# A change to a kernel

A Trainium2 kernel in raw Bass. Each change is traced through the code before it is run; then its result is given, and at the end why.

## The inputs

The reference program's inputs, by name, type and shape:

~~~text
L0_attn_x: float32 [4, 2048, 256]
L0_attn_sin: float32 [1369, 16]
L0_attn_cos: float32 [1369, 16]
L0_attn_w_qkv: float32 [256, 768]
L0_attn_b_qkv: float32 [768]
L0_attn_w_proj: float32 [256, 256]
L0_attn_b_proj: float32 [256]
L0_ffn_w_gate: float32 [704, 256]
L0_ffn_w_up: float32 [704, 256]
L0_ffn_w_down: float32 [256, 704]
~~~

## The kernel

This version passes the check below. Parts that the changes do not touch are left out, as marked.

~~~python
from contextlib import ExitStack
import concourse.bass as bass
from concourse import mybir
F32 = mybir.dt.float32
BF16 = mybir.dt.bfloat16
F32R = mybir.dt.float32r
I32 = mybir.dt.int32
ALU = mybir.AluOpType
ACT = mybir.ActivationFunctionType
AX = mybir.AxisListType
P = 128
B, N, C = 4, 2048, 256
H, DH = 16, 16
HALF = DH // 2
G = B * H
ROPE = 1369
PRE = N - ROPE
FF = 704
FH = FF // 2
BLK = 16
CT = C // P
CHUNK = 512
CHUNKS = N // CHUNK
NCH = B * CHUNKS
KT = N // P
TILES = B * KT
SCALE = 0.25
EPS = 1e-5
PARTS = 2
STACK = 3 * DH
MROWS = 3
ROWS = MROWS + STACK
SROW = 64
UNROLL = 4
FK = [(0, 128), (128, 128), (256, FH - 256)]
FULL, LESS = (0, 1, 3, 4), (2, 5)
BELOW = 1.0 + 2.0 ** -22
ROUND = 1.5 * 2.0 ** 22
EXPONENT = 0x7F800000
POWER_BITS, TO_ROUND = 0x40800000, 0x0B400000
TILES_S = KT * CHUNKS
PAIRS = TILES_S // 2
S_BANKS, T_BANKS, O_BANK = 4, 3, 7
W_STEPS = (0, 3, 5)
AHEAD = 20
M_AFTER = 51
VAR_STEPS = 6
LN_STEPS = 6
class Turn:
    def __init__(self, eng, i):
        self.eng, self.i, self.products = eng, i, {}
    def __mul__(self, k):
        if k not in self.products:
            self.products[k] = self.eng.snap(self.i * k)
        return self.products[k]
class At:
    def __init__(self, i, c):
        self.i, self.c, self.u = i, c, c % UNROLL
    def times(self, k, plus=0):
        return self.i * (UNROLL * k) + (self.c * k + plus)
    def back(self, steps):
        return At(self.i, self.c - steps)
    def static(self, c):
        return isinstance(self.i, int) and self.c == c
    def quad(self, k, plus=0):
        return self.i * k + (self.c // UNROLL * k + plus)
def wait_after(eng, sem, value):
    if not isinstance(value, int) or value > 0:
        eng.wait_ge(sem, value)
def run_straight(total, stages):
    for s in range(total + max(lag for lag, _ in stages)):
        for lag, fn in stages:
            if 0 <= s - lag < total:
                fn(At(0, s - lag))
def t_place(g, i):
    return 1 + g * (TILES_S + 1) + i + (i > M_AFTER)
def m_place(g):
    return 0 if g == 0 else 1 + (g - 1) * (TILES_S + 1) + M_AFTER + 1
def t_bank(place):
    return S_BANKS + place % T_BANKS
def norm_group(n, alone):
    if n.u != 3:
        return None
    if alone:
        return (n.back(-8), slice(4, 8)) if isinstance(n.i, int) and n.c >= TILES - 8 else None
    return n, slice(0, 8 if n.c >= 8 else 4)
def each_head(fn):
    for g in range(G):
        fn(At(0, g))
def layer_kernel(nc, x, xT, sinT, cosT, w_qk, w_v, b_qk, b_v, w_proj, b_proj, w_gate, w_up, w_down, eye, out):
    nc.disable_value_cache = True
    ctx = ExitStack()
    with ctx:
        def sb(name, shape, dt=F32):
            return ctx.enter_context(nc.sbuf_tensor(name, shape, dt))
        def sem(name):
            return ctx.enter_context(nc.semaphore(name))
        qk_dram = nc.dram_tensor("qk_parts", (B, 4, PARTS, 2, 8, HALF, N), F32, kind="Internal").ap()
        qk_heads = qk_dram.rearrange("b (m k) j s h d t -> (b m) k j s h d t", k=2)
        att_dram = nc.dram_tensor("att", (G, DH + 1, N), F32, kind="Internal").ap()
        inv_dram = nc.dram_tensor("inverse_sums", (G, N), F32, kind="Internal").ap()
        ps = ctx.enter_context(nc.psum_tensor("ps", [P, 8, 512], F32))
        ident = sb("ident", [P, P])
        ident16 = sb("ident16", [P, P], BF16)
        v_all = sb("v_all", [P, B * H * KT * DH])
        wgT = sb("wgT", [P, CT, FF])
        wuT = sb("wuT", [P, CT, FF])
        wdT = sb("wdT", [P, 6, C])
        wp = sb("wp", [P, CT, C])
        bp_bc = sb("bp_bc", [P, C])
# ... lines 111 to 118 left out
        def carve(start=0):
            at = [start]
            def take(words, pattern=None, dt=F32, **dims):
                a = arena[:, at[0]:at[0] + words]
                at[0] += words
                assert at[0] <= arena_words
                if dt != F32:
                    a = a.bitcast(dt)
                return a.rearrange(pattern, **dims) if pattern else a
            return take
        take = carve()
# ... lines 130 to 140 left out
        WIDTHS = (6 * C, 6 * C, 2 * FF)
# ... lines 142 to 149 left out
        take = carve(phase_a_end)
# ... lines 151 to 154 left out
        take = carve(m_rows_start)
        m_rows = [take(P)[0:MROWS * KT] for _ in range(2)]
        take = carve()
        pt = [take(N) for _ in range(2)]
        vs = [take(KT * 32, "p (t d) -> p t d", t=KT) for _ in range(2)]
        ost = [take(CHUNK) for _ in range(2)]
        sum_t = [take(KT) for _ in range(4)]
        at_r = [take(CT * P, "p (c t) -> p c t", c=CT) for _ in range(4)]
        sm_r = [take(CT * P, "p (c t) -> p c t", c=CT) for _ in range(4)]
        xr_r = [take(C) for _ in range(4)]
        y_r = [take(C) for _ in range(4)]
        x1_r = [take(C) for _ in range(4)]
        xh_r = [take(C) for _ in range(4)]
        xm_r = [take(C) for _ in range(2)]
        xhT_r = [take(C, "p (c t) -> p c t", c=CT) for _ in range(2)]
# ... lines 170 to 174 left out
        XB, HB = slice(0, C // BLK), slice(C // BLK, C // BLK + FF // BLK)
# ... lines 176 to 180 left out
        wffn_in = [sem(f"wffn_in{i}") for i in range(3)]
        xt_in = [sem(f"xt_in{i}") for i in range(2)]
        s_in = [sem(f"s_in{i}") for i in range(2)]
        t_in = [sem(f"t_in{i}") for i in range(2)]
        m_in = [sem(f"m_in{i}") for i in range(2)]
        sum_in = [sem(f"sum_in{i}") for i in range(4)]
        c_in = [sem(f"c_in{i}") for i in range(4)]
        parts_out = [sem(f"parts_out{i}") for i in range(2)]
        o_store = [sem(f"o_store{i}") for i in range(2)]
        inv_out = [sem(f"inv_out{i}") for i in range(4)]
        out_st = [sem(f"out_st{i}") for i in range(4)]
        w_pad, filled, w_step, w_quant, prep = (sem(n) for n in ("w_pad", "filled", "w_step", "w_quant", "prep"))
        wt_psum, wt_out, b_const, bias_psum, bias_done = (sem(n) for n in (
            "wt_psum", "wt_out", "b_const", "bias_psum", "bias_done"))
        qk_psum, qk_out, v_psum, v_out = (sem(n) for n in ("qk_psum", "qk_out", "v_psum", "v_out"))
        rot_ready, rotsin, t1_done, qr_done, hi_done, parts_ready = (sem(n) for n in (
            "rot_ready", "rotsin", "t1_done", "qr_done", "hi_done", "parts_ready"))
        s_psum, s_done, neg_max, m_step, m_split = (sem(n) for n in ("s_psum", "s_done", "neg_max", "m_step", "m_split"))
        mt_psum, mt_out, t_psum, p_ready = (sem(n) for n in ("mt_psum", "mt_out", "t_psum", "p_ready"))
        pv_step, v_staged, o_out, inverted = (sem(n) for n in ("pv_step", "v_staged", "o_out", "inverted"))
        att_n, xb_done, proj_psum, y_done, y_step = (sem(n) for n in (
            "att_n", "xb_done", "proj_psum", "y_done", "y_step"))
        var_step, std_done, ln_step, x1_done = (sem(n) for n in ("var_step", "std_done", "ln_step", "x1_done"))
        q_max, q_small, x_scaled, h_scaled, x_power, h_power, xq_step = (sem(n) for n in (
            "q_max", "q_small", "x_scaled", "h_scaled", "x_power", "h_power", "xq_step"))
        xr_step, xh_done, xhT_psum, xhT_out = (sem(n) for n in ("xr_step", "xh_done", "xhT_psum", "xhT_out"))
        gu_psum, e_done, h_done = (sem(n) for n in ("gu_psum", "e_done", "h_done"))
        hq_step, hr_step, hq_done, hT_psum, hT_out, dn_psum = (sem(n) for n in (
# ... lines 209 to 212 left out
        LEFT = FF - 5 * P
        block = ctx.enter_context(nc.Block())
        @block.sync
        def _(sp):
            def load_rows(dst, src, loaded):
                sp.dma_start(dst[:, 0:5, :], src[0:5 * P, :].rearrange("(r p) c -> p r c", p=P)).then_inc(loaded, 16)
                sp.dma_start(dst[0:LEFT, 5, :], src[5 * P:FF, :]).then_inc(loaded, 16)
            def load_x(n):
                wait_after(sp, v_psum, n.times(2, -2))
                sp.dma_start(xt[n.u % 2], xT.rearrange("(c p) t -> p c t", p=P)[:, :, bass.ds(n.times(CHUNK), CHUNK)]
                             ).then_inc(xt_in[n.u % 2], 16)
# ... lines 224 to 240 left out
            def load_rows_of(row, slot, bm, h8, loaded):
                heads = qk_heads[bm]
                q_rows, k_rows = (t[:, :].bitcast(F32) for t in (qst[slot], kst[slot]))
                sp.dma_start(k_rows[row:row + DH, :], heads[1, 0, :, h8]).then_inc(loaded, 16)
                sp.dma_start(k_rows[row + DH:row + 3 * DH, :], heads[1, 0:2, :, h8]).then_inc(loaded, 16)
                sp.dma_start(q_rows[row:row + 2 * DH, :], heads[0, 0:2, :, h8]).then_inc(loaded, 16)
                sp.dma_start(q_rows[row + 2 * DH:row + 3 * DH, :], heads[0, 0, :, h8]).then_inc(loaded, 16)
            def load_s(bm, h8):
                load_rows_of(SROW, h8 % 2, bm, h8, s_in[h8 % 2])
            def load_t(bm, h8):
                load_rows_of(MROWS, h8 % 2, bm, h8, t_in[h8 % 2])
            def store_parts(n):
                sp.wait_ge(parts_ready, n.times(1, 1))
                dst = qk_dram[n.quad(1)].rearrange("m j s h d t -> j (s h d) m t")
                for j, part in enumerate((hi[n.c % 2], qx[n.c % 3])):
                    sp.dma_start(dst[j, :, :, n.u * CHUNK:(n.u + 1) * CHUNK], part).then_inc(parts_out[n.c % 2], 16)
            def load_later_x(n):
                if not n.static(0) and not n.static(1):
                    load_x(n)
            def load_first_stack(n):
                if n.static(NCH - 3):
                    for p in range(2):
                        sp.wait_ge(parts_out[p], 16 * PARTS * CHUNKS // 2)
                    load_s(0, 0)
                    load_t(0, 0)
                    load_s(0, 1)
# ... lines 267 to 269 left out
            def load_maxima(g):
                sp.wait_ge(mt_out, g + 1)
                for j in range(MROWS):
                    sp.dma_start(qst[g % 2][j:j + 1, :].bitcast(F32),
                                 m_rows[g % 2][j * KT:(j + 1) * KT, :]).then_inc(m_in[g % 2], 16)
            load_maxima(0)
            def head(bm, c):
                g = bm * 8 + c if isinstance(bm, int) else G // 2
                g1, g2, g3, bm_t, bm_s = (k if isinstance(bm, int) else sp.snap(k) for k in (
                    bm * 8 + (c - 1), bm * 8 + (c - 2), bm * 8 + (c - 3), bm + (c + 1) // 8, bm + (c + 2) // 8))
                if g < G - 1:
                    if g >= 1:
                        sp.wait_ge(t_psum, bm * (8 * TILES_S) + c * TILES_S)
                    load_t(bm_t, (c + 1) % 8)
                if g < G - 2:
                    sp.wait_ge(s_psum, bm * (8 * PAIRS) + (c + 1) * PAIRS)
                    load_s(bm_s, (c + 2) % 8)
                if 1 <= g <= G:
                    sp.wait_ge(o_out, bm * 8 + c)
                    for qb in range(CHUNKS):
                        sp.dma_start(att_dram[g1, :, qb * CHUNK:(qb + 1) * CHUNK],
                                     ost[(c - 1) % 2][32 * qb:32 * qb + DH + 1, :]).then_inc(o_store[(c - 1) % 2], 16)
                if 2 <= g <= G + 1:
                    if g >= 6:
                        sp.wait_ge(inv_out[(c - 2) % 4], bm * 32 + 16 * ((c - 6) // 4 + 1))
                    sp.wait_ge(o_store[c % 2], bm * (64 * CHUNKS) + 16 * CHUNKS * ((c - 2) // 2 + 2))
                    sp.dma_start(sum_t[(c - 2) % 4], att_dram[g2, DH, :].rearrange("(p t) -> p t", p=P)
                                 ).then_inc(sum_in[(c - 2) % 4], 16)
                if g >= 3:
                    sp.wait_ge(inverted, bm * 8 + (c - 2))
                    sp.dma_start(inv_dram[g3].rearrange("(p t) -> p t", p=P), sum_t[(c - 3) % 4]
                                 ).then_inc(inv_out[(c - 3) % 4], 16)
                if g < G - 1:
                    load_maxima(g + 1)
            for c in range(8):
                head(0, c)
            for bm in range(1, G // 8 - 1):
                for c in range(8):
                    head(bm, c)
            for c in range(8):
                head(G // 8 - 1, c)
            att_v = att_dram.rearrange("(b g) r t -> b g r t", b=B)
            inv_v = inv_dram.rearrange("(b g) t -> b g t", b=B)
            def load_tile(b, q, c):
                if b or q:
                    sp.wait_ge(y_done, b * KT + q * 4 + (c - 3))
                for ct in range(CT):
                    heads, tokens = slice(ct * 8, ct * 8 + 8), bass.ds(q * (4 * P) + c * P, P)
                    sp.dma_start(at_r[c][:, ct], att_v[b, heads, 0:DH, tokens]).then_inc(c_in[c], 16)
                    sp.dma_start(sm_r[c][:, ct], inv_v[b, heads, tokens].unsqueeze(1).broadcast_to([8, DH, P])
                                 ).then_inc(c_in[c], 16)
                sp.dma_start(xr_r[c], x[bass.ds(b * N + q * (4 * P) + c * P, P), :]).then_inc(c_in[c], 16)
            for c in range(4):
                load_tile(0, 0, c)
            for c in range(3):
                head(G // 8, c)
            for p in range(2):
                sp.wait_ge(o_store[p], 16 * CHUNKS * (G // 2 + 1))
            for p in range(4):
                sp.wait_ge(inv_out[p], 16 * G // 4)
            for tile in range(4, TILES):
                load_tile(tile // KT, tile % KT // 4, tile % 4)
        @block.tensor
        def _(pe):
            def transpose_weights(w):
                pe.wait_ge(ident_in, 16)
                pe.wait_ge(w_quant, 2 * w + 2)
                if w < 2:
                    groups = [(ct, r) for ct in range(CT) for r in ((0, 4), (4, 6))]
                else:
                    groups = [(hf, r) for hf in range(2) for r in range(CT)]
                for k, (a, r) in enumerate(groups):
                    n = 4 * w + k
                    wait_after(pe, wt_out, n - 1)
                    if w < 2:
                        for j in range(*r):
                            rows = min(P, FF - j * P)
                            mm = nc.tensor.transpose(ps[:, 6 + n % 2, (j - r[0]) * P:(j - r[0]) * P + rows],
                                                     (wg_n, wu_n)[w][0:rows, j, a * P:a * P + P], ident[0:rows, 0:rows])
                    else:
                        for j, (f0, nf) in enumerate(FK):
                            mm = nc.tensor.transpose(ps[0:nf, 6 + n % 2, j * P:j * P + P],
                                                     wd_n[:, r, a * FH + f0:a * FH + f0 + nf], ident[:, :])
                    mm.then_inc(wt_psum, 1)
# ... lines 354 to 385 left out
            def s_tile(g, i):
                pair = i // 2
                if i == 0:
                    pe.wait_ge(s_in[g.u % 2], g.quad(128, 64 * (g.u // 2 + 1)))
                if i % 2 == 0 and not (g.static(0) and pair < 2):
                    pe.wait_ge(s_done, g.times(PAIRS, pair - 1))
                qt, kc = i // CHUNKS, i % CHUNKS
                q, k = qst[g.u % 2], kst[g.u % 2]
                mm = nc.tensor.matmul(ps[:, i % S_BANKS, :], q[SROW:SROW + STACK, qt * P:(qt + 1) * P],
                                      k[SROW:SROW + STACK, kc * CHUNK:(kc + 1) * CHUNK], start=True, stop=True)
                if i % 2:
                    mm.then_inc(s_psum, 1)
            def t_bank_free(place):
# ... lines 399 to 404 left out
                if back == 0 or i == M_AFTER + 1:
                    pe.wait_ge(mt_out, 1 if back == 0 else g + 2)
                else:
                    pe.wait_ge(p_ready, g * TILES_S + i - (i > M_AFTER) + 1)
            def m_tile(g):
                pe.wait_ge(m_split, g + 1)
                t_bank_free(m_place(g))
                nc.tensor.transpose(ps[0:MROWS * KT, t_bank(m_place(g)), 0:P // 2].bitcast(BF16),
                                    mp[g % 2].rearrange("p j q -> p (j q)"), ident16[:, :]).then_inc(mt_psum, 1)
            def t_tile(g, kb, qb):
                i = kb * CHUNKS + qb
                if i == 0:
                    pe.wait_ge(t_in[g.u % 2], g.quad(128, 64 * (g.u // 2 + 1)))
                    pe.wait_ge(m_in[g.c % 2], 16 * MROWS * (g.c // 2 + 1))
                t_bank_free(t_place(g.c, i))
                nc.tensor.matmul(ps[:, t_bank(t_place(g.c, i)), :], kst[g.u % 2][0:ROWS, kb * P:(kb + 1) * P],
                                 qst[g.u % 2][0:ROWS, qb * CHUNK:(qb + 1) * CHUNK],
                                 start=True, stop=True).then_inc(t_psum, 1)
            def pv(g, kb):
                if kb == 0:
                    pe.wait_ge(v_staged, g.times(1, 1))
                    wait_after(pe, o_out, g.times(1))
                pe.wait_ge(p_ready, g.times(TILES_S, CHUNKS * (kb + 1)))
                for qb in range(CHUNKS):
                    mm = nc.tensor.matmul(ps[32 * qb:32 * qb + 32, O_BANK, :], vs[g.u % 2][:, kb, :],
                                          pt[kb % 2][:, qb * CHUNK:(qb + 1) * CHUNK],
                                          start=(kb == 0), stop=(kb == KT - 1))
                mm.then_inc(pv_step, 1)
            def head(g):
                nxt, after = g.back(-1), g.back(-2)
                for kb in range(KT):
                    for qb in range(CHUNKS):
                        i = kb * CHUNKS + qb + AHEAD
                        if i < TILES_S and not g.static(G - 1):
                            s_tile(nxt, i)
                        elif i >= TILES_S and not g.static(G - 1) and not g.static(G - 2):
                            s_tile(after, i - TILES_S)
                        t_tile(g, kb, qb)
                        if kb * CHUNKS + qb == M_AFTER and not g.static(G - 1):
                            m_tile(g.c + 1)
                    if kb:
                        pv(g, kb - 1)
                    elif not g.static(0):
                        pv(g.back(1), KT - 1)
            for i in range(TILES_S):
                s_tile(At(0, 0), i)
            for i in range(AHEAD):
                s_tile(At(0, 1), i)
                if i == 7:
                    m_tile(0)
            pe.wait_ge(b_const, 2)
            pe.wait_ge(v_out, 2 * NCH)
            pe.wait_ge(bias_done, 1)
            each_head(head)
            pv(At(0, G - 1), KT - 1)
            pe.wait_ge(o_out, G)
            pe.wait_ge(s_done, G * PAIRS)
            def proj(n):
                pe.wait_ge(att_n, n.times(1, 1))
                wait_after(pe, y_done, n.times(1))
                for ct in range(CT):
                    mm = nc.tensor.matmul(ps[:, 0, 0:C], at_r[n.u][:, ct], wp[:, ct], start=(ct == 0), stop=(ct == CT - 1))
                mm.then_inc(proj_psum, 1)
            def xT_tile(n):
                pe.wait_ge(xh_done, n.times(1, 1))
                wait_after(pe, xhT_out, n.times(1))
                wait_after(pe, hT_out, n.times(2, -4))
                for ct in range(CT):
                    mm = nc.tensor.transpose(ps[:, 1, C + ct * P:C + (ct + 1) * P],
                                             xh_r[n.u][:, ct * P:(ct + 1) * P], ident[:, :])
                mm.then_inc(xhT_psum, 1)
            def hT_tile(n):
                pe.wait_ge(hq_done, n.times(2, 2))
# ... lines 478 to 525 left out
            def v_out_of_psum(n):
                for v in range(2):
                    k0 = n.u * 4 + 2 * v
                    dst = v_all[:, bass.ds(n.quad(H * KT * DH), H * KT * DH)].rearrange("p (h t d) -> p t h d", h=H, t=KT)
                    nc.scalar.activation(dst[:, k0:k0 + 2], ps[:, 4 + v, :].rearrange("p (t h d) -> p t h d", t=2, h=H),
                                         ACT.Copy).then_inc(v_out, 1)
# ... lines 532 to 550 left out
            def maxima(g):
                act.wait_ge(mt_psum, g + 1)
                if g >= 2:
                    act.wait_ge(m_in[g % 2], 16 * MROWS * (g // 2))
                nc.scalar.activation(m_rows[g % 2], ps[0:MROWS * KT, t_bank(m_place(g)), 0:P // 2].bitcast(BF16), ACT.Copy
                                     ).then_inc(mt_out, 1)
            def out_of_psum(g):
                act.wait_ge(pv_step, g.times(KT, KT))
                act.wait_ge(o_store[g.u % 2], g.quad(32 * CHUNKS, 16 * CHUNKS * (g.u // 2 + 1)))
                nc.scalar.activation(ost[g.u % 2], ps[:, O_BANK, :], ACT.Copy).then_inc(o_out, 1)
            def head(g):
                for kb in range(KT):
                    wait_after(act, pv_step, g.times(KT, kb - 1))
                    for qb in range(CHUNKS):
                        i = kb * CHUNKS + qb
                        act.wait_ge(t_psum, g.times(TILES_S, i + 1))
                        nc.scalar.activation(pt[kb % 2][:, qb * CHUNK:(qb + 1) * CHUNK],
                                             ps[:, t_bank(t_place(g.c, i)), :], ACT.Exp).then_inc(p_ready, 1)
                        if not g.static(0) and kb == 1 and qb == 0:
                            out_of_psum(g.back(1))
                        if i == M_AFTER and not g.static(G - 1):
                            maxima(g.c + 1)
# ... lines 573 to 575 left out
            def norm1(n):
                act.wait_ge(ln_step, n.quad(LN_STEPS, LN_STEPS))
                wait_after(act, y2_done, n.times(1, -3))
                nc.scalar.activation(x1_r[n.u], y_r[n.u], ACT.Identity, bias=shift[:, n.u:n.u + 1],
                                     scale=rstd[:, n.u:n.u + 1]).then_inc(x1_done, 1)
            def norm2(n):
                act.wait_ge(ln_step, n.quad(LN_STEPS, 3 * LN_STEPS))
                wait_after(act, out_st[n.u], n.quad(16))
                nc.scalar.activation(o_r[n.u], y2_r[n.u], ACT.Identity, bias=shift[:, 4 + n.u:5 + n.u],
                                     scale=rstd[:, 4 + n.u:5 + n.u]).then_inc(o_done, 1)
            def store_out(n):
                act.wait_ge(o_done, n.times(1, 1))
                act.dma_start(out[bass.ds(n.times(P), P), :], o_r[n.u]).then_inc(out_st[n.u], 16)
            def xT_out(n):
                act.wait_ge(xhT_psum, n.times(1, 1))
                wait_after(act, gu_psum, n.times(2, -2))
                nc.scalar.activation(xhT_r[n.u % 2], ps[:, 1, C:2 * C].rearrange("p (c t) -> p c t", c=CT),
                                     ACT.Copy).then_inc(xhT_out, 1)
# ... lines 594 to 602 left out
            def silu(n):
                wait_after(act, h_done, n.times(2, -2))
                for hf in range(2):
                    act.wait_ge(gu_psum, n.times(2, hf + 1))
                    nc.scalar.activation(e_r[n.u % 2][:, hf * FH:(hf + 1) * FH], ps[:, 2 + 2 * hf, 0:FH], ACT.Silu
                                         ).then_inc(e_done, 1)
            def deviation(n, alone):
                if group := norm_group(n, alone):
                    e, cols = group
                    act.wait_ge(var_step, e.quad(VAR_STEPS, VAR_STEPS))
                    nc.scalar.activation(std[:, cols], var[:, cols], ACT.Sqrt).then_inc(std_done, 1)
# ... lines 614 to 619 left out
        def _(dve):
            def quantise(jobs):
                def v(a):
                    return a.rearrange("p (b e) -> p b e", e=BLK)
                def bc(a, blocks):
                    return a.unsqueeze(2).broadcast_to([P, blocks, BLK])
# ... lines 626 to 646 left out
            def quantise_weights(w):
                if w == 0:
                    dve.wait_ge(w_pad, 1)
                wait_after(dve, w_quant, 2 * w)
                dve.wait_ge(wffn_in[w], 32 if w < 2 else 16)
                quantise([(w_nat[w], w_nat[w], w_m[:, 0:WIDTHS[w]], w_am[w], w_sc[w], w_inv[w], w_step,
                           lambda k: 8 * w + k, WIDTHS[w] // BLK)])
# ... lines 654 to 665 left out
            def times_cos(n):
                x = qx[n.c % 3]
                dve.wait_ge(rot_ready, n.times(2, 2))
                nc.vector.tensor_tensor(x, x, cos_t[:, n.u * CHUNK:(n.u + 1) * CHUNK].unsqueeze(1)
                                        .broadcast_to([P, 4, CHUNK]), ALU.mult).then_inc(t1_done, 1)
# ... lines 671 to 679 left out
            def later_weights(n):
                for w in (1, 2):
                    if n.static(W_STEPS[w]):
                        quantise_weights(w)
# ... lines 684 to 698 left out
            def invert_sums(g):
                dve.wait_ge(sum_in[g.u], g.quad(16, 16))
                nc.vector.reciprocal(sum_t[g.u], sum_t[g.u]).then_inc(inverted, 1)
# ... lines 702 to 727 left out
            def inverse_std(n, alone):
# ... lines 729 to 733 left out
                def link(k, ins):
                    ins.then_inc(ln_step, 1)
                    dve.wait_ge(ln_step, e.quad(LN_STEPS, k))
                dve.wait_ge(std_done, e.quad(1, 1))
                if cols.start == 0:
                    wait_after(dve, x1_done, e.times(1, -3))
                if cols.stop == 8:
                    wait_after(dve, o_done, e.back(8).times(1, -3))
                link(1, nc.vector.reciprocal(sd, sd))
                link(2, nc.vector.tensor_tensor(t, sd, sd, ALU.mult))
                link(3, nc.vector.tensor_tensor(t, t, var[:, cols], ALU.mult))
                link(4, nc.vector.tensor_scalar(t, t, -0.5, 1.5, ALU.mult, ALU.add))
                link(5, nc.vector.tensor_tensor(r, sd, t, ALU.mult))
                nc.vector.scalar_tensor_tensor(out=shift[:, cols], in0=sums[:, cols], scalar=-0.5, in1=r,
                                               op0=ALU.mult, op1=ALU.mult).then_inc(ln_step, 1)
            def residual1(n):
                dve.wait_ge(proj_psum, n.times(1, 1))
                dve.wait_ge(xb_done, n.times(1, 1))
                wait_after(dve, x1_done, n.times(1, -3))
                nc.vector.tensor_tensor(y_r[n.u], ps[:, 0, 0:C], xr_r[n.u], ALU.add).then_inc(y_done, 1)
                dve.wait_ge(y_done, n.times(1, 1))
                nc.vector.bn_stats(bn[:, n.u], y_r[n.u]).then_inc(y_step, 1)
            def residual2(n):
                dve.wait_ge(dn_psum, n.times(1, 1))
                wait_after(dve, o_done, n.times(1, -3))
                nc.vector.tensor_tensor(y2_r[n.u], ps[:, 7, 0:C], x1_r[n.u], ALU.add).then_inc(y2_done, 1)
                dve.wait_ge(y2_done, n.times(1, 1))
                nc.vector.bn_stats(bn[:, 4 + n.u], y2_r[n.u]).then_inc(y2_step, 1)
            def blocks(a):
                return a.rearrange("p (b e) -> p b e", e=BLK)
            def over(small, cols):
                return small[:, cols].unsqueeze(2).broadcast_to([P, cols.stop - cols.start, BLK])
            def scales(p, cols, turn):
                nc.vector.tensor_scalar(q_inv[p][:, cols], q_am[p][:, cols], BELOW / 6.0, 1e-12 * BELOW, ALU.mult, ALU.max
                                        ).then_inc(q_small, 1)
                nc.vector.tensor_scalar(q_sc[p][:, cols], q_am[p][:, cols], 1.0 / 6.0, 1e-12, ALU.mult, ALU.max
                                        ).then_inc(q_small, 1)
                dve.wait_ge(q_small, turn.times(3, 1))
                nc.vector.reciprocal(q_inv[p][:, cols], q_inv[p][:, cols]).then_inc(q_small, 1)
                dve.wait_ge(q_small, turn.times(3, 3))
            def largest_x(n):
                dve.wait_ge(x1_done, n.times(1, 1))
                wait_after(dve, xhT_psum, n.times(1, -3))
                wait_after(dve, xh_done, n.times(1, -1))
                nc.vector.tensor_reduce(q_am[n.u % 2][:, XB], blocks(x1_r[n.u]), AX.X, ALU.max, apply_absolute_value=True
                                        ).then_inc(q_max, 1)
            def largest_h(n):
                wait_after(dve, hq_done, n.times(2, -2))
                dve.wait_ge(h_done, n.times(2, 2))
                nc.vector.tensor_reduce(q_am[n.u % 2][:, HB], blocks(hh_r[n.u]), AX.X, ALU.max, apply_absolute_value=True
                                        ).then_inc(q_max, 1)
            def scale_x(n):
                nc.vector.tensor_tensor(blocks(xh_r[n.u]), blocks(x1_r[n.u]), over(q_inv[n.u % 2], XB), ALU.mult
                                        ).then_inc(x_scaled, 1)
            def scale_h(n):
                nc.vector.tensor_tensor(blocks(hh_r[n.u]), blocks(hh_r[n.u]), over(q_inv[n.u % 2], HB), ALU.mult
                                        ).then_inc(h_scaled, 1)
            def powers_x(n):
                dve.wait_ge(x_scaled, n.times(1, 1))
                nc.vector.tensor_scalar(xm_r[n.u % 2].bitcast(I32), xh_r[n.u].bitcast(I32), POWER_BITS, TO_ROUND,
                                        ALU.bitwise_and, ALU.bitwise_xor).then_inc(x_power, 1)
            def powers_h(n):
                dve.wait_ge(h_scaled, n.times(1, 1))
                nc.vector.tensor_scalar(hm_r[n.u % 2].bitcast(I32), hh_r[n.u].bitcast(I32), POWER_BITS, TO_ROUND,
                                        ALU.bitwise_and, ALU.bitwise_xor).then_inc(h_power, 1)
            def round_x(n):
                dve.wait_ge(x_power, n.times(1, 1))
                nc.vector.scalar_tensor_tensor(out=xh_r[n.u], in0=xm_r[n.u % 2], scalar=ROUND, in1=xh_r[n.u],
                                               op0=ALU.max, op1=ALU.add).then_inc(xq_step, 1)
            def round_h(n):
                dve.wait_ge(h_power, n.times(1, 1))
                nc.vector.scalar_tensor_tensor(out=hh_r[n.u], in0=hm_r[n.u % 2], scalar=ROUND, in1=hh_r[n.u],
                                               op0=ALU.max, op1=ALU.add).then_inc(hq_step, 1)
            def quantise_xh(n):
                p, h = n.u % 2, n.back(2)
# ... lines 809 to 816 left out
                largest_h(h)
                dve.wait_ge(q_max, n.times(2, 0))
                scales(p, slice(0, HB.stop), n)
                scale_x(n)
                scale_h(h)
                powers_x(n)
                powers_h(h)
                round_x(n)
                round_h(h)
            def quantise_last_h(n):
                if n.static(TILES - 2) or n.static(TILES - 1):
                    largest_h(n)
                    dve.wait_ge(q_max, n.c + TILES + 1)
                    scales(n.u % 2, HB, n.back(-2))
                    scale_h(n)
                    powers_h(n)
                    round_h(n)
            def silu_up(n):
                wait_after(dve, hT_psum, n.times(2, -6))
                for hf in range(2):
                    cols = slice(hf * FH, (hf + 1) * FH)
                    dve.wait_ge(e_done, n.times(2, hf + 1))
                    nc.vector.tensor_tensor(hh_r[n.u][:, cols], ps[:, 3 + 2 * hf, 0:FH], e_r[n.u % 2][:, cols],
                                            ALU.mult).then_inc(h_done, 1)
            run_straight(TILES, [
                (3, lambda n: inverse_std(n, False)), (11, lambda n: inverse_std(n, True)),
# ... lines 843 to 845 left out
        def _(pool):
            nc.gpsimd.memset(wg_n[LEFT:P, 5, :], 0.0)
            nc.gpsimd.memset(wu_n[LEFT:P, 5, :], 0.0).then_inc(w_pad, 1)
            def round_weights(w):
                pool.wait_ge(w_step, 8 * w + 8)
                v, sc = w_nat[w].rearrange("p (b e) -> p b e", e=BLK), w_sc[w].unsqueeze(2)
                nc.gpsimd.tensor_tensor(w_nat[w], w_nat[w], w_m[:, 0:WIDTHS[w]], ALU.subtract).then_inc(w_quant, 1)
                pool.wait_ge(w_quant, 2 * w + 1)
                nc.gpsimd.tensor_tensor(v, v, sc.broadcast_to([P, WIDTHS[w] // BLK, BLK]), ALU.mult).then_inc(w_quant, 1)
            round_weights(0)
            pool.wait_ge(prep, 4)
            def times_sin(n):
                p = n.u % 2
                pool.wait_ge(rot_ready, n.times(2, 2))
                nc.gpsimd.tensor_tensor(rot[p], rot[p], sin_t[:, n.u * CHUNK:(n.u + 1) * CHUNK].unsqueeze(1)
                                        .broadcast_to([P, 4, CHUNK]), ALU.mult).then_inc(rotsin, 1)
            def low_part(n):
                x = qx[n.c % 3]
                pool.wait_ge(hi_done, n.times(1, 1))
                nc.gpsimd.tensor_tensor(x, x, hi[n.u % 2], ALU.subtract).then_inc(parts_ready, 1)
            def later_weights(n):
                for w in (1, 2):
                    if n.static(W_STEPS[w]):
                        round_weights(w)
            run_straight(NCH, [(0, times_sin), (1, low_part), (0, later_weights)])
            pool.wait_ge(parts_ready, NCH)
            for p in range(2):
                pool.wait_ge(parts_out[p], 16 * PARTS * NCH // 2)
            for s in range(2):
                mm = nc.gpsimd.memset(kst[s][0:MROWS, :].bitcast(F32), 1.0)
            mm.then_inc(b_const, 1)
            pool.wait_ge(b_const, 1)
            nc.gpsimd.memset(ones[:, :], 1.0)
            for p in range(2):
                nc.gpsimd.memset(vs[p][:, :, DH + 1:], 0.0)
                mm = nc.gpsimd.memset(vs[p][:, :, DH:DH + 1], 1.0)
            mm.then_inc(b_const, 1)
            pool.wait_ge(v_out, 2 * NCH)
            pool.wait_ge(b_const, 2)
            def stage_v(g):
                nc.gpsimd.tensor_copy(vs[g.u % 2][:, :, 0:DH], v_all[:, bass.ds(g.times(KT * DH), KT * DH)]
                                      .rearrange("p (t d) -> p t d", t=KT)).then_inc(v_staged, 1)
            def split_maxima(g):
                p, first = g.u % 2, 3 * g.c
                pool.wait_ge(neg_max, g.c + 1)
                nc.gpsimd.tensor_tensor(mp[p][:, 0], nm[p], ones[:, :], ALU.mult).then_inc(m_step, 1)
                pool.wait_ge(m_step, first + 1)
                nc.gpsimd.tensor_tensor(res[p], nm[p], mp[p][:, 0], ALU.subtract).then_inc(m_step, 1)
                pool.wait_ge(m_step, first + 2)
                nc.gpsimd.tensor_tensor(mp[p][:, 1], res[p], ones[:, :], ALU.mult).then_inc(m_step, 1)
                pool.wait_ge(m_step, first + 3)
                nc.gpsimd.tensor_tensor(mp[p][:, 2], res[p], mp[p][:, 1], ALU.subtract).then_inc(m_split, 1)
                stage_v(g)
            each_head(split_maxima)
            pool.wait_ge(bias_done, 1)
            pool.wait_ge(pv_step, G * KT)
            def normalise(n):
                pool.wait_ge(c_in[n.u], n.quad(80, 80))
                nc.gpsimd.tensor_tensor(at_r[n.u], at_r[n.u], sm_r[n.u], ALU.mult).then_inc(att_n, 1)
                nc.gpsimd.tensor_tensor(xr_r[n.u], xr_r[n.u], bp_bc[:, :], ALU.add).then_inc(xb_done, 1)
            def rounded(t, m, sc, step, at, done, blocks):
                v = t.rearrange("p (b e) -> p b e", e=BLK)
                nc.gpsimd.tensor_scalar(m, m, ROUND, None, ALU.max).then_inc(step, 1)
                pool.wait_ge(step, at[0])
                nc.gpsimd.tensor_tensor(t, t, m, ALU.subtract).then_inc(step, 1)
                pool.wait_ge(step, at[1])
                nc.gpsimd.tensor_tensor(v, v, sc.unsqueeze(2).broadcast_to([P, blocks, BLK]), ALU.mult).then_inc(done, 1)
            def round_x(n):
                pool.wait_ge(xq_step, n.times(1, 1))
                rounded(xh_r[n.u], xm_r[n.u % 2], q_sc[n.u % 2][:, XB], xr_step, [n.times(2, k) for k in (1, 2)], xh_done, C // BLK)
            def round_h(n):
                p, nb = n.u % 2, FH // BLK
                for hf in range(2):
                    cols = slice(hf * FH, (hf + 1) * FH)
                    pool.wait_ge(hq_step, n.times(1, 1))
                    rounded(hh_r[n.u][:, cols], hm_r[p][:, cols], q_sc[p][:, HB.start + hf * nb:HB.start + (hf + 1) * nb], hr_step,
                            [n.times(4, 2 * hf + k) for k in (1, 2)], hq_done, nb)
            run_straight(TILES, [(1, normalise), (6, round_x), (8, round_h)])
def kernel(**inputs):
    import numpy as np
    import concourse.bacc as bacc
    from concourse.bass_utils import run_bass_kernel_spmd
    a = {k.removeprefix("L0_"): np.asarray(v) for k, v in inputs.items()}
    x, w, b = a["attn_x"], a["attn_w_qkv"], a["attn_b_qkv"]
    def halves_first(t):
        rows = t.shape[0]
        return t.reshape(rows, 2, 2, 8, 2, HALF).transpose(0, 2, 1, 4, 3, 5).reshape(rows, 2 * C)
    arrays = {
        "x": x.reshape(B * N, C),
        "xT": x.reshape(B * N, C).T,
        "sinT": a["attn_sin"].T,
        "cosT": a["attn_cos"].T,
        "w_qk": halves_first(w[:, 0:2 * C]),
        "w_v": w[:, 2 * C:],
        "b_qk": halves_first(b[None, 0:2 * C]).reshape(4, P).T,
        "b_v": b[2 * C:].reshape(CT, P).T,
        "w_proj": a["attn_w_proj"],
        "b_proj": a["attn_b_proj"],
        "w_gate": a["ffn_w_gate"],
        "w_up": a["ffn_w_up"],
        "w_down": a["ffn_w_down"],
        "eye": np.eye(P, dtype=np.float32),
    }
    arrays = {k: np.ascontiguousarray(v) for k, v in arrays.items()}
    nc = bacc.Bacc("TRN2", target_bir_lowering=False, num_devices=1)
    args = [nc.dram_tensor(f"in_{k}", v.shape, mybir.dt.from_np(v.dtype), kind="ExternalInput").ap()
            for k, v in arrays.items()]
    out = nc.dram_tensor("out", (B * N, C), F32, kind="ExternalOutput").ap()
    layer_kernel(nc, *args, out)
    r = run_bass_kernel_spmd(nc, [{f"in_{k}": v for k, v in arrays.items()}], core_ids=[0])
    return r.results[0]["out"].reshape(B, N, C)
~~~

## The check

Each version is built for the chip and then run in the instruction-level simulator with its race detector on. The run must end, and the outputs must be finite and agree with the reference within bounds. A version can fail by a data race, a semaphore race, a deadlock, NaN or inf, wrong values, a read of memory that it has not written, or a refusal by the build. The simulator fills memory that was never written with NaN and refuses most reads of bytes that still belong to an earlier tile.

## Change 1, to the kernel above

~~~diff
--- before.py
+++ after.py
@@ -44,6 +44,13 @@
 W_STEPS = (0, 3, 5)
 AHEAD = 20
 M_AFTER = 51
+HALF_AFTER = (1, 3)
+X_JOBS = B * N // CHUNK
+JOBS = X_JOBS + B * CT * CHUNKS
+JOB_BUFS = 3
+JOB_AT = list(range(X_JOBS)) + [H * (b + 1) + 4 + j for b in range(B - 1) for j in range(CT * CHUNKS)]
+FIRST_LATE = len(JOB_AT)
+LATE_FROM = 6
 VAR_STEPS = 6
 LN_STEPS = 6
 class Turn:
@@ -98,6 +105,8 @@
         qk_dram = nc.dram_tensor("qk_parts", (B, 4, PARTS, 2, 8, HALF, N), F32, kind="Internal").ap()
         qk_heads = qk_dram.rearrange("b (m k) j s h d t -> (b m) k j s h d t", k=2)
         att_dram = nc.dram_tensor("att", (G, DH + 1, N), F32, kind="Internal").ap()
+        xb_dram = nc.dram_tensor("x_and_bias", (B * N, C), F32, kind="Internal").ap()
+        scaled_dram = nc.dram_tensor("att_scaled", (B, CT, P, N), F32, kind="Internal").ap()
         inv_dram = nc.dram_tensor("inverse_sums", (G, N), F32, kind="Internal").ap()
         ps = ctx.enter_context(nc.psum_tensor("ps", [P, 8, 512], F32))
         ident = sb("ident", [P, P])
@@ -160,7 +169,7 @@
         ost = [take(CHUNK) for _ in range(2)]
         sum_t = [take(KT) for _ in range(4)]
         at_r = [take(CT * P, "p (c t) -> p c t", c=CT) for _ in range(4)]
-        sm_r = [take(CT * P, "p (c t) -> p c t", c=CT) for _ in range(4)]
+        jobs = [take(2 * CHUNK) for _ in range(JOB_BUFS)]
         xr_r = [take(C) for _ in range(4)]
         y_r = [take(C) for _ in range(4)]
         x1_r = [take(C) for _ in range(4)]
@@ -184,6 +193,9 @@
         t_in = [sem(f"t_in{i}") for i in range(2)]
         m_in = [sem(f"m_in{i}") for i in range(2)]
         sum_in = [sem(f"sum_in{i}") for i in range(4)]
+        job_in = [sem(f"job_in{i}") for i in range(JOB_BUFS)]
+        job_out = [sem(f"job_out{i}") for i in range(JOB_BUFS)]
+        job_done = sem("job_done")
         c_in = [sem(f"c_in{i}") for i in range(4)]
         parts_out = [sem(f"parts_out{i}") for i in range(2)]
         o_store = [sem(f"o_store{i}") for i in range(2)]
@@ -198,8 +210,7 @@
         s_psum, s_done, neg_max, m_step, m_split = (sem(n) for n in ("s_psum", "s_done", "neg_max", "m_step", "m_split"))
         mt_psum, mt_out, t_psum, p_ready = (sem(n) for n in ("mt_psum", "mt_out", "t_psum", "p_ready"))
         pv_step, v_staged, o_out, inverted = (sem(n) for n in ("pv_step", "v_staged", "o_out", "inverted"))
-        att_n, xb_done, proj_psum, y_done, y_step = (sem(n) for n in (
-            "att_n", "xb_done", "proj_psum", "y_done", "y_step"))
+        proj_psum, y_done, y_step = (sem(n) for n in ("proj_psum", "y_done", "y_step"))
         var_step, std_done, ln_step, x1_done = (sem(n) for n in ("var_step", "std_done", "ln_step", "x1_done"))
         q_max, q_small, x_scaled, h_scaled, x_power, h_power, xq_step = (sem(n) for n in (
             "q_max", "q_small", "x_scaled", "h_scaled", "x_power", "h_power", "xq_step"))
@@ -273,6 +284,38 @@
                     sp.dma_start(qst[g % 2][j:j + 1, :].bitcast(F32),
                                  m_rows[g % 2][j * KT:(j + 1) * KT, :]).then_inc(m_in[g % 2], 16)
             load_maxima(0)
+            att_v = att_dram.rearrange("(b g) r t -> b g r t", b=B)
+            inv_v = inv_dram.rearrange("(b g) t -> b g t", b=B)
+            def job_place(j):
+                b, rest = divmod(j - X_JOBS, CT * CHUNKS)
+                return b, rest // CHUNKS, slice(rest % CHUNKS * CHUNK, rest % CHUNKS * CHUNK + CHUNK)
+            def load_job(j):
+                buf, loaded = jobs[j % JOB_BUFS], job_in[j % JOB_BUFS]
+                if j >= JOB_BUFS:
+                    sp.wait_ge(job_out[j % JOB_BUFS], 16 * (j // JOB_BUFS))
+                if j < X_JOBS:
+                    for s in range(0, 4, 2):
+                        sp.dma_start(buf[:, s * C:(s + 2) * C].rearrange("p (s c) -> p s c", c=C),
+                                     x[j * CHUNK + s * P:j * CHUNK + (s + 2) * P, :].rearrange("(s p) c -> p s c", p=P)
+                                     ).then_inc(loaded, 16)
+                    return
+                b, ct, tokens = job_place(j)
+                if j == X_JOBS + b * CT * CHUNKS:
+                    for p in range(4):
+                        sp.wait_ge(inv_out[p], 16 * (b + 1) * H // 4)
+                heads = slice(ct * 8, ct * 8 + 8)
+                sp.dma_start(buf[:, 0:CHUNK], att_v[b, heads, 0:DH, tokens]).then_inc(loaded, 16)
+                sp.dma_start(buf[:, CHUNK:2 * CHUNK], inv_v[b, heads, tokens].unsqueeze(1).broadcast_to([8, DH, CHUNK])
+                             ).then_inc(loaded, 16)
+            def store_job(j):
+                buf, stored = jobs[j % JOB_BUFS], job_out[j % JOB_BUFS]
+                sp.wait_ge(job_done, j + 1)
+                if j < X_JOBS:
+                    sp.dma_start(xb_dram[j * CHUNK:(j + 1) * CHUNK, :].rearrange("(s p) c -> p s c", p=P),
+                                 buf.rearrange("p (s c) -> p s c", c=C)).then_inc(stored, 16)
+                else:
+                    b, ct, tokens = job_place(j)
+                    sp.dma_start(scaled_dram[b, ct, :, tokens], buf[:, 0:CHUNK]).then_inc(stored, 16)
             def head(bm, c):
                 g = bm * 8 + c if isinstance(bm, int) else G // 2
                 g1, g2, g3, bm_t, bm_s = (k if isinstance(bm, int) else sp.snap(k) for k in (
@@ -299,6 +342,10 @@
                     sp.wait_ge(inverted, bm * 8 + (c - 2))
                     sp.dma_start(inv_dram[g3].rearrange("(p t) -> p t", p=P), sum_t[(c - 3) % 4]
                                  ).then_inc(inv_out[(c - 3) % 4], 16)
+                if g - 2 in JOB_AT:
+                    store_job(JOB_AT.index(g - 2))
+                if g in JOB_AT:
+                    load_job(JOB_AT.index(g))
                 if g < G - 1:
                     load_maxima(g + 1)
             for c in range(8):
@@ -308,27 +355,34 @@
                     head(bm, c)
             for c in range(8):
                 head(G // 8 - 1, c)
-            att_v = att_dram.rearrange("(b g) r t -> b g r t", b=B)
-            inv_v = inv_dram.rearrange("(b g) t -> b g t", b=B)
-            def load_tile(b, q, c):
-                if b or q:
-                    sp.wait_ge(y_done, b * KT + q * 4 + (c - 3))
-                for ct in range(CT):
-                    heads, tokens = slice(ct * 8, ct * 8 + 8), bass.ds(q * (4 * P) + c * P, P)
-                    sp.dma_start(at_r[c][:, ct], att_v[b, heads, 0:DH, tokens]).then_inc(c_in[c], 16)
-                    sp.dma_start(sm_r[c][:, ct], inv_v[b, heads, tokens].unsqueeze(1).broadcast_to([8, DH, P])
-                                 ).then_inc(c_in[c], 16)
-                sp.dma_start(xr_r[c], x[bass.ds(b * N + q * (4 * P) + c * P, P), :]).then_inc(c_in[c], 16)
-            for c in range(4):
-                load_tile(0, 0, c)
+            def load_tile(n):
+                b, c = n // KT, n % 4
+                if n >= 4:
+                    sp.wait_ge(y_done, n - 3)
+                tokens = slice(n % KT * P, n % KT * P + P)
+                sp.dma_start(at_r[c], scaled_dram[b].rearrange("c p t -> p c t")[:, :, tokens]).then_inc(c_in[c], 16)
+                sp.dma_start(xr_r[c], xb_dram[n * P:(n + 1) * P, :]).then_inc(c_in[c], 16)
+            def jobs_stored(count):
+                for p in range(JOB_BUFS):
+                    sp.wait_ge(job_out[p], 16 * ((count - p + JOB_BUFS - 1) // JOB_BUFS))
+            jobs_stored(FIRST_LATE)
+            for n in range(4):
+                load_tile(n)
             for c in range(3):
                 head(G // 8, c)
             for p in range(2):
                 sp.wait_ge(o_store[p], 16 * CHUNKS * (G // 2 + 1))
-            for p in range(4):
-                sp.wait_ge(inv_out[p], 16 * G // 4)
-            for tile in range(4, TILES):
-                load_tile(tile // KT, tile % KT // 4, tile % 4)
+            for j in range(FIRST_LATE, FIRST_LATE + 2):
+                load_job(j)
+            for n in range(4, TILES):
+                late = (n - LATE_FROM - 2) // 2 + FIRST_LATE
+                if n % 2 == 0 and FIRST_LATE <= late < JOBS:
+                    store_job(late)
+                    if late + 2 < JOBS:
+                        load_job(late + 2)
+                if n == (B - 1) * KT:
+                    jobs_stored(JOBS)
+                load_tile(n)
         @block.tensor
         def _(pe):
             def transpose_weights(w):
@@ -420,16 +474,19 @@
                 nc.tensor.matmul(ps[:, t_bank(t_place(g.c, i)), :], kst[g.u % 2][0:ROWS, kb * P:(kb + 1) * P],
                                  qst[g.u % 2][0:ROWS, qb * CHUNK:(qb + 1) * CHUNK],
                                  start=True, stop=True).then_inc(t_psum, 1)
-            def pv(g, kb):
-                if kb == 0:
+            def pv(g, kb, half):
+                if kb == 0 and half == 0:
                     pe.wait_ge(v_staged, g.times(1, 1))
                     wait_after(pe, o_out, g.times(1))
-                pe.wait_ge(p_ready, g.times(TILES_S, CHUNKS * (kb + 1)))
+                if half == 0:
+                    pe.wait_ge(p_ready, g.times(TILES_S, CHUNKS * (kb + 1)))
+                first = half * CHUNK // 2
                 for qb in range(CHUNKS):
-                    mm = nc.tensor.matmul(ps[32 * qb:32 * qb + 32, O_BANK, :], vs[g.u % 2][:, kb, :],
-                                          pt[kb % 2][:, qb * CHUNK:(qb + 1) * CHUNK],
-                                          start=(kb == 0), stop=(kb == KT - 1))
-                mm.then_inc(pv_step, 1)
+                    mm = nc.tensor.matmul(ps[32 * qb:32 * qb + 32, O_BANK, first:first + CHUNK // 2], vs[g.u % 2][:, kb, :],
+                                          pt[kb % 2][:, qb * CHUNK + first:qb * CHUNK + first + CHUNK // 2],
+                                          start=(kb == 0 and half == 0), stop=(kb == KT - 1 and half == 1))
+                if half:
+                    mm.then_inc(pv_step, 1)
             def head(g):
                 nxt, after = g.back(-1), g.back(-2)
                 for kb in range(KT):
@@ -442,10 +499,11 @@
                         t_tile(g, kb, qb)
                         if kb * CHUNKS + qb == M_AFTER and not g.static(G - 1):
                             m_tile(g.c + 1)
-                    if kb:
-                        pv(g, kb - 1)
-                    elif not g.static(0):
-                        pv(g.back(1), KT - 1)
+                        if qb in HALF_AFTER:
+                            if kb:
+                                pv(g, kb - 1, HALF_AFTER.index(qb))
+                            elif not g.static(0):
+                                pv(g.back(1), KT - 1, HALF_AFTER.index(qb))
             for i in range(TILES_S):
                 s_tile(At(0, 0), i)
             for i in range(AHEAD):
@@ -456,11 +514,12 @@
             pe.wait_ge(v_out, 2 * NCH)
             pe.wait_ge(bias_done, 1)
             each_head(head)
-            pv(At(0, G - 1), KT - 1)
+            for half in range(2):
+                pv(At(0, G - 1), KT - 1, half)
             pe.wait_ge(o_out, G)
             pe.wait_ge(s_done, G * PAIRS)
             def proj(n):
-                pe.wait_ge(att_n, n.times(1, 1))
+                pe.wait_ge(c_in[n.u], n.quad(32, 32))
                 wait_after(pe, y_done, n.times(1))
                 for ct in range(CT):
                     mm = nc.tensor.matmul(ps[:, 0, 0:C], at_r[n.u][:, ct], wp[:, ct], start=(ct == 0), stop=(ct == CT - 1))
@@ -748,7 +807,6 @@
                                                op0=ALU.mult, op1=ALU.mult).then_inc(ln_step, 1)
             def residual1(n):
                 dve.wait_ge(proj_psum, n.times(1, 1))
-                dve.wait_ge(xb_done, n.times(1, 1))
                 wait_after(dve, x1_done, n.times(1, -3))
                 nc.vector.tensor_tensor(y_r[n.u], ps[:, 0, 0:C], xr_r[n.u], ALU.add).then_inc(y_done, 1)
                 dve.wait_ge(y_done, n.times(1, 1))
@@ -820,8 +878,8 @@
                 scale_x(n)
                 scale_h(h)
                 powers_x(n)
+                round_x(n)
                 powers_h(h)
-                round_x(n)
                 round_h(h)
             def quantise_last_h(n):
                 if n.static(TILES - 2) or n.static(TILES - 1):
@@ -885,6 +943,16 @@
             def stage_v(g):
                 nc.gpsimd.tensor_copy(vs[g.u % 2][:, :, 0:DH], v_all[:, bass.ds(g.times(KT * DH), KT * DH)]
                                       .rearrange("p (t d) -> p t d", t=KT)).then_inc(v_staged, 1)
+            def job(j):
+                buf = jobs[j % JOB_BUFS]
+                pool.wait_ge(job_in[j % JOB_BUFS], 32 * (j // JOB_BUFS + 1))
+                if j < X_JOBS:
+                    v = buf.rearrange("p (s c) -> p s c", c=C)
+                    nc.gpsimd.tensor_tensor(v, v, bp_bc[:, :].unsqueeze(1).broadcast_to([P, 4, C]), ALU.add
+                                            ).then_inc(job_done, 1)
+                else:
+                    nc.gpsimd.tensor_tensor(buf[:, 0:CHUNK], buf[:, 0:CHUNK], buf[:, CHUNK:2 * CHUNK], ALU.mult
+                                            ).then_inc(job_done, 1)
             def split_maxima(g):
                 p, first = g.u % 2, 3 * g.c
                 pool.wait_ge(neg_max, g.c + 1)
@@ -896,13 +964,15 @@
                 pool.wait_ge(m_step, first + 3)
                 nc.gpsimd.tensor_tensor(mp[p][:, 2], res[p], mp[p][:, 1], ALU.subtract).then_inc(m_split, 1)
                 stage_v(g)
+                if g.c - 2 in JOB_AT:
+                    job(JOB_AT.index(g.c - 2))
+            pool.wait_ge(bias_done, 1)
             each_head(split_maxima)
-            pool.wait_ge(bias_done, 1)
             pool.wait_ge(pv_step, G * KT)
-            def normalise(n):
-                pool.wait_ge(c_in[n.u], n.quad(80, 80))
-                nc.gpsimd.tensor_tensor(at_r[n.u], at_r[n.u], sm_r[n.u], ALU.mult).then_inc(att_n, 1)
-                nc.gpsimd.tensor_tensor(xr_r[n.u], xr_r[n.u], bp_bc[:, :], ALU.add).then_inc(xb_done, 1)
+            def late_job(n):
+                j = (n.c - LATE_FROM) // 2 + FIRST_LATE
+                if n.c % 2 == 0 and FIRST_LATE <= j < JOBS:
+                    job(j)
             def rounded(t, m, sc, step, at, done, blocks):
                 v = t.rearrange("p (b e) -> p b e", e=BLK)
                 nc.gpsimd.tensor_scalar(m, m, ROUND, None, ALU.max).then_inc(step, 1)
@@ -920,7 +990,7 @@
                     pool.wait_ge(hq_step, n.times(1, 1))
                     rounded(hh_r[n.u][:, cols], hm_r[p][:, cols], q_sc[p][:, HB.start + hf * nb:HB.start + (hf + 1) * nb], hr_step,
                             [n.times(4, 2 * hf + k) for k in (1, 2)], hq_done, nb)
-            run_straight(TILES, [(1, normalise), (6, round_x), (8, round_h)])
+            run_straight(TILES, [(6, round_x), (8, round_h), (8, late_job)])
 def kernel(**inputs):
     import numpy as np
     import concourse.bacc as bacc
~~~

### Trace

1. The hunks in the diff's order.
- Constants: `HALF_AFTER`, `X_JOBS`, `JOBS`, `JOB_BUFS`, `JOB_AT`, `FIRST_LATE`, `LATE_FROM`.
- DRAM: `xb_dram`, `scaled_dram`.
- Arena: `sm_r` (4 x 256 words) becomes `jobs` (3 x 1024 words), moving `xr_r` and later buffers up.
- Semaphores: `job_in`, `job_out`, `job_done` added; `att_n`, `xb_done` removed.
- SP: `load_job`/`store_job` inside `head`; new `load_tile`; `jobs_stored`; late jobs between tile loads.
- PE: `pv` split into two 256-column halves of bank 7; `proj` waits on `c_in`.
- DVE: `residual1` loses the `xb_done` wait; `round_x` moves before `powers_h(h)`.
- Pool: `job`, moved `bias_done` wait, `late_job` replacing `normalise`.

2. Constants by number. `X_JOBS` = 8192/512 = 16 and `JOBS` = 16 + 32 = 48. `JOB_AT` is 0..15, 20..27, 36..43, 52..59, so `FIRST_LATE` = 40. Late jobs are 40..47.

3. Arena. Growth is 2048 words. `jobs` sits at 4096+1024+1024+64+1024 = 7232 up to 10304, and `xr_r` then ends at 11328. Do these reach attention's own small buffers after `phase_a_end`? The phase A lines are left out, but `qx` (3 x 2048), `hi` and `rot` (2 x 2048 each) and `xt` (2 x 1024) alone would put that end beyond 16000 words if carved there. `arena_words` is not printed, so the total cannot be formed.

4. First job against phase A data. SP reaches `head(0, 0)` after `load_maxima(0)` waits `mt_out` 1. That follows `m_tile(0)`, which follows `m_split` 1 from Pool, and Pool earlier waited all `parts_out`, `parts_ready` and `v_out`. The printed users of the old bytes are ordered before the DMA.

5. Half products in PSUM. Kb 0, half 0 has `start=(kb == 0 and half == 0)`, writing columns 0..255. The Trainium skill's PSUM page says such a first matmul clears the bits over the whole 2 KiB bank in the quadrants written. Kb 0, half 1 has start False and finds clear bits in 256..511, so it overwrites. Kb 1 then adds in both halves. Each `qb` owns one quadrant, so the four groups do not disturb each other.

6. Does the earlier `pv` position lock with ACT? Head g, kb 1: PE issues T tiles 4 and 5, then half 0 waits `o_out` g and `p_ready` g*64+4. ACT reaches kb 1, qb 0 with T tile 4, runs `out_of_psum(g-1)` on `pv_step` g*16, given at kb 0 after qb 3. Both proceed. `pt[kb % 2]` is rewritten only once `pv_step` covers half 1 of kb-2, and matmuls complete in order. At tile 51 `m_tile` still precedes the second half. No cycle.

7. Moved `bias_done` wait on Pool. `split_maxima(0)` now follows it, and PE needs `m_split` 1 at `m_tile(0)` before its own `bias_done` wait. Does the bias depend on `m_split`? Its producer lies in left-out lines, so nothing is charged here.

8. Early jobs. Job 0 loads at SP head 0, is computed in `split_maxima(2)`, and is stored at SP head 2. Each job has two input DMAs, matching `32 * (j // JOB_BUFS + 1)`. Job 3 loads at head 3 with `job_out[0]` at 16, stored at head 2. At head 2 Pool's job follows `m_split` 3, whose S tiles were issued in PE head 1, so SP is freed. The x layout is 4 x 256 words both on load and store. Pool's operands are all fp32 SBUF.

9. Job 16 at head 20 waits every `inv_out[p]` at 64, that is heads 0..15. Head 16's inverse on slot 0 was issued only after its `sum_t` load waited `inv_out[0]` at 64, so no later increment can stand in for an earlier one. The heads' attention rows were covered by the `o_store` waits before the sums. Ordered.

10. `jobs_stored(40)` gives 14, 13, 13 stores for buffers 0, 1, 2, which matches jobs 0..39. `jobs_stored(48)` gives 16 each. Tiles 0..47 read b below 3, all stored; tile 48 has the second wait. Tile loads increment `c_in` by 32, matching `n.quad(32, 32)`. DVE's read of `xr_r` is ordered through `proj_psum`, since PE waited on both loads. `load_tile(n)` waits `y_done` n-3, meaning tile n-4 has been consumed.

11. DVE order. `round_x(n)` waits `x_power` n+1, just issued by `powers_x(n)`. `powers_h` uses the other tile's `hm_r` and `hh_r`, so the swap alters no operand.

12. Late jobs on SP. Jobs 40 and 41 are loaded before the loop. At n = 8, `late = (8 - 6 - 2) // 2 + 40` = 40, so SP executes `store_job(40)`, which does `sp.wait_ge(job_done, j + 1)`, value 41. Only afterwards does the same trip reach `load_tile(8)`. Tiles loaded so far are 0..7.

13. Late jobs on Pool. The stages are `(6, round_x), (8, round_h), (8, late_job)`. `late_job` picks j = 40 at `n.c` = 6, since (6-6)//2+40 = 40; smaller even values give 37..39 and are skipped. With lag 8 that is step s = 14. At s = 14 Pool first runs `round_x` with n = 8, then `round_h(6)`, then `job(40)`. Does `round_x(8)` need something SP has not loaded?

14. Pool's `round_x(8)` waits `xq_step` 9. DVE gives one increment per tile in its `round_x(n)`, so the ninth is tile 8's. Before it, `largest_x(8)` waits `x1_done` 9. ACT's `norm1(8)` waits `ln_step` of the group with quad 2, formed from tiles 8..11 because `norm_group` acts at `u == 3`. Tile 8's own `y_r` needs `proj(8)`, which waits `c_in[0]` at 2*32+32 = 96. That value needs `load_tile(8)`: tiles 0 and 4 give only 64.

15. The cycle is closed: SP waits for job 40 before loading tile 8; Pool waits for tile 8's quantised x before job 40. Could `job_done` reach 41 otherwise? Its only increments are Pool's `job` calls, and 0..39 give exactly 40. Could another write to `c_in[0]` exist? Only the two DMAs of `load_tile` are printed. ACT issues only output stores in the printed code, and its queue does not load tiles. Left-out parts of `quantise_xh` cannot make tile 8's data appear. Every schedule meets this.

16. Weighing. The deadlock at n = 8 is certain on the printed lines and independent of timing. The halves, counts and DRAM orders hold; the unprinted bias producer and arena limit are lesser doubts, the latter being a build refusal if it struck. The forecast is that the kernel builds, attention runs through, and the final phase stops with SP at `job_done` 41 and Pool at `xq_step` 9.

Verdict before the run: it deadlocks (chance of passing: 3 in 100).

### Result

The version deadlocked.

~~~text
DeadlockException: Deadlock detected!
simulate(): machine quiescent with 21 timeline(s) still parked — deadlock:
  core 0 I-1923: parked on SemWait { wait: SyncWait { sync_type: semaphore, id: 125, ant_name: Some("job_done"), wait_mode: sem_ge_imm, wait_value: Some(41), wait_reg: None }, receive_overhead_ns: 0 }
  core 0 I-26709: parked on SemWait { wait: SyncWait { sync_type: semaphore, id: 126, ant_name: Some("c_in0"), wait_mode: sem_ge_imm, wait_value: Some(96), wait_reg: None }, receive_overhead_ns: 12 }
  core 0 I-38945: parked on SemWait { wait: SyncWait { sync_type: semaphore, id: 193, ant_name: Some("gu_psum"), wait_mode: sem_ge_imm, wait_value: Some(7), wait_reg: None }, receive_overhead_ns: 8 }
  core 0 I-44983: parked on SemWait { wait: SyncWait { sync_type: semaphore, id: 175, ant_name: Some("proj_psum"), wait_mode: sem_ge_imm, wait_value: Some(9), wait_reg: None }, receive_overhead_ns: 11 }
  core 0 I-48482: parked on SemWait { wait: SyncWait { sync_type: semaphore, id: 188, ant_name: Some("xq_step"), wait_mode: sem_ge_imm, wait_value: Some(5), wait_reg: None }, receive_overhead_ns: 35 }
[cut]
~~~

## Trying a fix

Step 15 found the cycle. `job_done` 41 is SP's wait, `c_in0` 96 is PE's, `proj_psum` 9 is DVE's; Pool stops at `xq_step` 5, not 9, so DVE takes `residual1(8)` before `round_x(4)`. Job 40 follows `round_x(8)`, which likely needs tile 12 loaded. `store_job(40)` must come later.

~~~diff
--- before.py
+++ after.py
@@ -376,5 +376,5 @@
                 load_job(j)
             for n in range(4, TILES):
-                late = (n - LATE_FROM - 2) // 2 + FIRST_LATE
+                late = (n - LATE_FROM - 10) // 2 + FIRST_LATE
                 if n % 2 == 0 and FIRST_LATE <= late < JOBS:
                     store_job(late)
~~~

Job 40 is now stored at n = 16, with tiles up to 15 loaded and 12 needed, and each later job keeps that distance. Pool first waits for job 42's load after `round_x(12)`, while SP needs only `y_done` 12 to reach it. The last store comes at n = 30, before `jobs_stored(JOBS)` at 48. The order of DVE's left-out stages is inferred from the message, and a wrong value or a race in the final phase may have been hidden. Chance of passing: 87 in 100.

The patched version passed the check.

The pass confirms that the later store removes the cycle; the patched version was not run on a chip. The patch cures the fault and gives up storing each late job, and loading jobs 42 to 47, eight tiles earlier. The need for tile 12 rests on left-out stage lags, and no run tested that distance alone. "SP needs only `y_done` 12" is false: `store_job(40)` also waits for `job_done` 41 before `load_job(42)`.

## Why change 1 failed

Each instruction stream runs in order, so a wait in SP's loop for a job of Pool may not precede a load that Pool's steps before that job need; this follows from the code. Before the change SP's tile loop waited on `y_done` alone, and `normalise(n)` itself waited only for its own tile's loads. The same waits would stop a chip too (not run); the Trainium skill's page "Debugging Trainium Hangs" names an unsatisfiable set of waits as a usual cause.

The trace in hindsight. The forecast of a deadlock was right. Steps 12 to 15 decided it. Step 16 is false in "Pool at `xq_step` 9": the message shows 5, which is `round_x(4)`. The cycle of step 14 would bind if Pool got there, but it stops four tiles earlier. Step 8 is false in "whose S tiles were issued in PE head 1": head 2's tiles 0 to 19 are issued in PE head 0 through `after`, and 20 to 63 in head 1. Step 3's phase A sizes were a guess from left-out lines, and step 7 left the bias producer open. The kernel built, Pool passed `bias_done` and reached the final phase, and the patched version passed, so neither doubt came true.

To carry over. When a store that waits on another engine's work is placed inside a load loop, find the step at which that engine does the work, list what its earlier steps in program order need, and check that all those loads precede the wait, counting how far ahead each engine's software pipeline runs.
